# A change to a kernel

A Trainium2 kernel in raw Bass. Each change is traced through the code before it is run; then its result is given, and at the end why.

## The inputs

From the reference program:

~~~python
kernel_name = 'mk_macaron_d1_jaxref_r4_d3e0fe'
_drawn_inputs = setup_inputs
def setup_inputs(seed: int=0):
    np.random.seed(seed)
    _w = jnp.asarray
    def _L0_attn_setup():
        import jax, jax.numpy as jnp
        import numpy as np
        B_SZ, T, D_IN, H = (8, 256, 256, 256)
        key = jax.random.key(seed)
        ks = jax.random.split(key, 9)
        lim_u = 1.0 / np.sqrt(D_IN)
        return {'x': jax.random.normal(ks[0], (B_SZ, T, D_IN), dtype=jnp.float32), 'W_u': jax.random.uniform(ks[1], (H, D_IN), jnp.float32, -lim_u, lim_u), 'b_u': jax.random.uniform(ks[2], (H,), jnp.float32, -lim_u, lim_u), 'W_g': jax.random.uniform(ks[3], (H, D_IN), jnp.float32, -lim_u, lim_u), 'b_g': jax.random.uniform(ks[4], (H,), jnp.float32, -lim_u, lim_u), 'A': jnp.eye(H, dtype=jnp.float32) * 0.6, 'Bm': jax.random.normal(ks[5], (H, H), dtype=jnp.float32), 'Cm': jax.random.normal(ks[6], (H, H), dtype=jnp.float32), 'D': jax.random.normal(ks[7], (H,), dtype=jnp.float32)}
    _L0_attn_in = _L0_attn_setup()
    def _L0_ffn_setup():
        import math
        import jax, jax.numpy as jnp
        from jax import lax
        import numpy as np
        E = 16
        K = 2
        CF = 1.25
        key = jax.random.key(seed)
        k0, k1, k2, k3, k4 = jax.random.split(key, 5)
        B, S, D, H = (2, 512, 256, 256)
        scale = 0.02
        return {'x': jax.random.normal(k0, (B, S, D), dtype=jnp.float32), 'router_w': jax.random.normal(k1, (D, E), dtype=jnp.float32) * scale, 'gate_w': jax.random.normal(k2, (E, D, H), dtype=jnp.float32) * scale, 'up_w': jax.random.normal(k3, (E, D, H), dtype=jnp.float32) * scale, 'down_w': jax.random.normal(k4, (E, H, D), dtype=jnp.float32) * scale}
    _L0_ffn_in = _L0_ffn_setup()
    _d = {'L0_attn_x': _L0_attn_in['x'], 'L0_attn_W_u': _L0_attn_in['W_u'], 'L0_attn_b_u': _L0_attn_in['b_u'], 'L0_attn_W_g': _L0_attn_in['W_g'], 'L0_attn_b_g': _L0_attn_in['b_g'], 'L0_attn_A': _L0_attn_in['A'], 'L0_attn_Bm': _L0_attn_in['Bm'], 'L0_attn_Cm': _L0_attn_in['Cm'], 'L0_attn_D': _L0_attn_in['D'], 'L0_ffn_router_w': _L0_ffn_in['router_w'], 'L0_ffn_gate_w': _L0_ffn_in['gate_w'], 'L0_ffn_up_w': _L0_ffn_in['up_w'], 'L0_ffn_down_w': _L0_ffn_in['down_w']}
    _x0 = _d['L0_attn_x']
    _d['L0_attn_x'] = jax.random.normal(jax.random.fold_in(jax.random.key(seed), 1), (4, 2048, 256), dtype=_x0.dtype)
    del _x0
    return _d
def setup_inputs(seed=0):
    import zlib
    import numpy as np
    out = dict(_drawn_inputs(seed))
    spreads = {}
    factors = {'L0_attn_b_g': 3.414,
     'L0_attn_D': 3.651,
     'L0_ffn_router_w': 8.0,
     'L0_ffn_gate_w': 8.0,
     'L0_ffn_up_w': 8.0,
     'L0_ffn_down_w': 8.0}
    for name, (base, spread) in spreads.items():
        noise = np.random.default_rng([zlib.crc32(name.encode()), seed]).standard_normal(out[name].shape)
        drawn = base * np.exp(spread * noise) if base else spread * noise
        out[name] = jnp.asarray(drawn.astype(out[name].dtype))
    for name, factor in factors.items():
        out[name] = (out[name] * factor).astype(out[name].dtype)
    return out
~~~

## The kernel

This version passes the check below. Parts that the changes do not touch are left out, as marked.

~~~python
from contextlib import ExitStack
import concourse.bass as bass
from concourse import mybir
ALU = mybir.AluOpType
ACT = mybir.ActivationFunctionType
F32 = mybir.dt.float32
F32R = mybir.dt.float32r
BF16 = mybir.dt.bfloat16
U32 = mybir.dt.uint32
X = mybir.AxisListType.X
P = 128
R = 4
STEPS = 16
D = 256
C = D // P
E = 16
K = 2
TOKENS = 4 * 2048
COLS = R * P
BATCHES = 4
CHUNKS = TOKENS // STEPS // BATCHES
CAPACITY = -(-TOKENS * K * 5 // (E * 4))
REGION = TOKENS
BLOCKS = TOKENS * K // P + E
SLOTS = E * REGION + E * P
NOBODY = 1 << 20
UNDERFLOW = -104.0
EPS = 1e-5
PLAN, KEEP = 6, 7
SLOT_E = E // 2
W_COLS = 3 * D
U = 8
G = U // 2
TURNS = BLOCKS // U
SPAN = 2
LEAD = 3
LAG = 7
PAD = LAG - G
LEVELS = CHUNKS.bit_length() - 1
SQUARES = LEVELS + STEPS.bit_length() - 2
def wait(eng, sem, value):
    if not isinstance(value, int) or value > 0:
        eng.wait_ge(sem, value)
def run_steps(eng, tick, total=STEPS, first=2, split=None, done=0):
    for i in range(done, first):
        tick(i, i // 2, i % 2)
    bounds = [first // 2] + ([split // 2] if split else []) + [STEPS // 2]
    for lo, hi in zip(bounds, bounds[1:]):
        with eng.Fori(lo, hi) as t:
            for par in range(2):
                if split:
                    tick(2 * t + par, t, par, hi == split // 2)
                else:
                    tick(2 * t + par, t, par)
    for i in range(STEPS, total):
        tick(i, i // 2, i % 2)
def inside(i, lag):
    return not isinstance(i, int) or 0 <= i - lag < STEPS
def run_blocks(eng, tick, extra, first=1):
    for b in range(U * first):
        tick(b, b // U, b % U)
    with eng.Fori(first, TURNS - 1) as t:
        for u in range(U):
            tick(U * t + u, t, u)
    for u in range(U + extra):
        tick(BLOCKS - U + u, TURNS - 1 + u // U, u % U)
def groups(t, u, ahead=0):
    g = u // G + ahead
    return g % 2, t + g // 2
def is_block(b, lag):
    return not isinstance(b, int) or 0 <= b - lag < BLOCKS
def macaron(nc, x, W_u, b_u, W_g, b_g, A, Bm, Cm, Dv, router_w, gate_w, up_w, down_w, out):
    x_v = x.rearrange("b (q r i) d -> i (b q) r d", r=R, i=STEPS)
    out_v = out.rearrange("b (q r i) d -> i (b q) r d", r=R, i=STEPS)
    def dram(name, shape, dt):
        return nc.dram_tensor(name, shape, dt, kind="Internal").ap()
# ... lines 77 to 82 left out
    split_d = dram("split_d", [SLOT_E, P, 2 * C * W_COLS], F32)
    pow_d = dram("pow_d", [SQUARES, P, C * D], F32)
    xn_v = [t.rearrange("(i p r) d -> i p (r d)", p=P, r=R) for t in xn_d]
    pair_v = [t.rearrange("(i p q) d -> i p (q d)", p=P, q=R * K) for t in pair_d]
    with ExitStack() as ctx:
        def sb(name, shape, dt):
            return ctx.enter_context(nc.sbuf_tensor(name, shape, dt))
        def sem(name):
            return ctx.enter_context(nc.semaphore(name))
        def sems(name, n):
            return [sem(f"{name}{i}") for i in range(n)]
# ... lines 94 to 101 left out
        before = sb("before", [P, P], BF16)
# ... lines 103 to 156 left out
        def part(at, shape):
            n = 1
            for s in shape:
                n *= s
            names = "abcd"[:len(shape)]
            pat = f"p ({' '.join(names)}) -> p {' '.join(names)}"
            return work[:, at:at + n].rearrange(pat, **dict(zip(names, shape)))
        x_in = part(0, [2, R, D])
        pair_in = part(2048, [2, R, K, D])
        xn = part(6144, [2, R, D])
        xnT = part(8192, [C, COLS])
        sig = part(9216, [C, COLS])
# ... lines 169 to 174 left out
        pw = part(5120, [C, D])
        pwT = part(5632, [C, D])
        def ring_part(at):
            return ring[:].rearrange("p s j c w -> p (s j c w)")[:, at:at + 2 * C * COLS].rearrange(
                "p (j c n) -> p j c n", j=2, c=C)
# ... lines 180 to 191 left out
        bank = [ctx.enter_context(nc.psum_tensor(f"bank{i}", [P, 512], F32)) for i in range(8)]
# ... lines 193 to 217 left out
        shift_done = sem("shift_done")
        xn_ready = sem("xn_ready")
        xn_stored = sems("xn_stored", 2)
        xnT_in_psum = sem("xnT_in_psum")
        xnT_ready = sem("xnT_ready")
# ... lines 223 to 237 left out
        square_in_psum = sem("square_in_psum")
        square_ready = sem("square_ready")
        square_stored = sem("square_stored")
        plan_pe = sem("plan_pe")
        plan_dve = sem("plan_dve")
# ... lines 243 to 291 left out
        def phase_end(eng, k):
            eng.drain().then_inc(phase_done, 1)
            eng.wait_ge(phase_done, 5 * k)
        def wait_apart(eng, *waits):
            ready = [(sem, v if isinstance(v, int) else eng.compute_val(v)) for sem, v in waits
                     if not isinstance(v, int) or v > 0]
            eng.wait_ge(phase_done, 5)
            for sem, v in ready:
                eng.wait_ge(sem, v)
        LN_ROUTE, LN_SSM = (0, 2 * STEPS), STEPS
        XL_ROUTE, XL_SSM, XL_SECOND, XL_LAST = (16 * n * STEPS // 2 for n in range(4))
        def layernorm(dve, n, par):
            for r in range(R):
                ins = nc.vector.bn_stats(stats[:, r, :], x_in[:, par, r, :])
            ins.then_inc(stats_done, 1)
            wait_apart(dve, (stats_done, n + 1))
            for r in range(R):
                ins = nc.vector.bn_aggr(mv[:, r, :], stats[:, r, :])
            ins.then_inc(mv_done, 1)
            dve.wait_ge(mv_done, n + 1)
            wait(dve, rstd_done, n)
            nc.vector.tensor_scalar(var[:], mv[:, :, 1], EPS, None, ALU.add).then_inc(var_done, 1)
        def normalize(dve, n, par):
            wait(dve, xnT_in_psum, n - 1)
            dve.wait_ge(rstd_done, n + 1)
            for r in range(R):
                ins = nc.vector.tensor_scalar(xn[:, par, r, :], x_in[:, par, r, :], mv[:, r, 0:1],
                                              rstd[:, r:r + 1], ALU.subtract, ALU.mult)
            ins.then_inc(xn_ready, 1)
        def rstd_step(pool, n):
            pool.wait_ge(var_done, n + 1)
            wait(pool, xn_ready, n)
            nc.gpsimd.tensor_tensor(rstd[:], var[:], minus_half[:], ALU.pow).then_inc(rstd_done, 1)
        def turn_xn(pe, n, par):
            pe.wait_ge(xn_ready, n + 1)
            wait(pe, xnT_ready, n)
            for c in range(C):
                for r in range(R):
                    ins = nc.tensor.transpose(bank[c][:, r * P:(r + 1) * P],
                                              xn[:, par, r, c * P:(c + 1) * P], ident[:])
            ins.then_inc(xnT_in_psum, 1)
        def copy_xnT(act, n, users, used):
            act.wait_ge(xnT_in_psum, n + 1)
            wait(act, users, used)
            for c in range(C):
                ins = nc.scalar.copy(xnT[:, c, :], bank[c][:])
            ins.then_inc(xnT_ready, 1)
        def ends_of(h, c):
            half = BATCHES // 2
            return ends[:, c, :].rearrange("p (b n) -> p b n", b=BATCHES)[:, half * h:half * (h + 1), :]
        def level_part(h, m, width):
            half = BATCHES // 2
            return bank[4 + 2 * h + m][:, 0:half * width].rearrange("p (b n) -> p b n", b=half)
        def flat(ap):
            names = "abcd"[:len(ap.shape) - 1]
            return ap.rearrange(f"p {' '.join(names)} -> p ({' '.join(names)})")
        block = ctx.enter_context(nc.Block())
        @block.sync
        def _(sp):
            def load_x(i, t, par):
                wait(sp, xn_ready, i - 1)
                sp.dma_start(x_in[:, par], x_v[i]).then_inc(x_loaded[par], 16)
            load_x(0, 0, 0)
            for n, w in enumerate((W_u, W_g, Bm, A, Cm)):
                sp.dma_start(raw[:, n], w.rearrange("(c p) d -> p c d", p=P)).then_inc(raw_loaded, 16)
            sp.dma_start(pw[:], A.rearrange("(c p) d -> p c d", p=P)).then_inc(raw_loaded, 16)
            load_x(1, 0, 1)
            sp.dma_start(r_w[:], router_w.rearrange("(c p) e -> p c e", p=P)).then_inc(router_loaded, 16)
            for dst, b in ((bias_u, b_u), (bias_g, b_g)):
                for c in range(C):
                    sp.dma_start(dst[:, c:c + 1],
                                 b.rearrange("(c p a) -> c p a", p=P, a=1)[c]).then_inc(small_loaded, 16)
            sp.dma_start(d_row[:], Dv.rearrange("(a d) -> a d", a=1).broadcast_to([P, D])).then_inc(small_loaded, 16)
            phase_end(sp, 1)
            def load_route(i, t, par):
                if inside(i, 0):
                    if inside(i, 2):
                        load_x(i, t, par)
                        sp.wait_ge(experts_split, 8 * (i - 1))
                    e = t if par else SLOT_E + t
                    for k, w in enumerate((gate_w, up_w, down_w)):
                        sp.dma_start(raw_w[:, par, :, k * D:(k + 1) * D],
                                     w[e].rearrange("(c p) h -> p c h", p=P)).then_inc(raw_w_loaded[par], 16)
                if inside(i, 2) and par == 0:
                    sp.wait_ge(experts_split, 8 * (i - 1))
                    wait(sp, split_saved, 16 * (t - 1))
                    sp.dma_start(split_d[t - 1], flat(split_w[:])).then_inc(split_saved, 16)
            run_steps(sp, load_route, STEPS + 1, first=4)
            sp.wait_ge(split_saved, 16 * SLOT_E)
            phase_end(sp, 2)
            def load_ids(f):
                def load(b, t, u):
                    par, n = groups(t, u)
                    if u % G == 0 and (f or not isinstance(b, int) or b >= U):
                        wait_apart(sp, (ids_loaded[par], 16 * G * (f * TURNS + n)))
                    row = sp.value_load(block_r[0:1, bass.ds(b, 1)], min_val=0, max_val=SLOTS - P)
                    sp.dma_start(slot_ids[:, bass.ds(b, 1)],
                                 slot_d[f][bass.ds(row, P), :]).then_inc(ids_loaded[par], 16)
                run_blocks(sp, load, 0)
            load_ids(0)
            for par in range(2):
                sp.dma_start(x_in[:, par], x_v[par]).then_inc(x_loaded[par], 16)
            phase_end(sp, 3)
            def load_ssm(i, t, par):
                if inside(i, 2):
                    wait(sp, x1_stored[par], 16 * t)
                    sp.dma_start(x_in[:, par], x_v[i]).then_inc(x_loaded[par], 16)
                wait(sp, pair1_added, i - 1)
                sp.dma_start(flat(pair_in[:, par]), pair_v[0][i]).then_inc(pair_loaded[par], 16)
            run_steps(sp, load_ssm)
            sp.wait_ge(pair1_added, STEPS)
            for k in range(LEVELS):
                wait(sp, level_in_psum, 2 * (k - 1))
                sp.dma_start(flat(level_w[:, k % 2]), pow_d[SQUARES - LEVELS + k]).then_inc(level_loaded[k % 2], 16)
            phase_end(sp, 4)
            def second_pass(i, t, par):
                if inside(i, 0):
                    if inside(i, 2):
                        sp.wait_ge(experts_split, 8 * (E + i - 1))
                    for k, w in enumerate((gate_w, up_w, down_w)):
                        sp.dma_start(raw_chunk[:, par, k * D:(k + 1) * D],
                                     w[t, par * P:(par + 1) * P, :]).then_inc(raw_w_loaded[par], 16)
                if inside(i, 2):
                    sp.wait_ge(x2_ready, 2 * (i - 1))
                    sp.dma_start(x2_d[i - 2], flat(x_in[:, par])).then_inc(x2_stored[par], 16)
                if inside(i, 0):
                    wait(sp, ssm_in_psum, 2 * (i - 1))
                    sp.dma_start(flat(e_in[:, par]), e_d[i]).then_inc(e_loaded[par], 16)
                    if inside(i, 2):
                        wait_apart(sp, (x2_stored[par], 16 * t),
                                   (xn_ready, LN_ROUTE[1] + i - 1))
                    sp.dma_start(flat(x_in[:, par]), x1_d[i]).then_inc(x_loaded[par], 16)
            run_steps(sp, second_pass, STEPS + 2)
            for par in range(2):
                sp.wait_ge(x2_stored[par], 8 * STEPS)
            phase_end(sp, 5)
            load_ids(1)
            for par in range(2):
                sp.dma_start(flat(x_in[:, par]), x2_d[par]).then_inc(x_loaded[par], 16)
            phase_end(sp, 6)
            def last_pass(i, t, par):
                if inside(i, 2):
                    sp.wait_ge(out_ready, i - 1)
                    sp.dma_start(out_v[i - 2], x_in[:, par]).then_inc(out_stored[par], 16)
                if inside(i, 0):
                    sp.dma_start(flat(pair_in[:, par]), pair_v[1][i]).then_inc(pair_loaded[par], 16)
                    if inside(i, 2):
                        sp.wait_ge(out_stored[par], 16 * t)
                        sp.dma_start(flat(x_in[:, par]), x2_d[i]).then_inc(x_loaded[par], 16)
            run_steps(sp, last_pass, STEPS + 2)
            for par in range(2):
                sp.wait_ge(out_stored[par], 8 * STEPS)
        @block.gpsimd
        def _(pool):
            nc.gpsimd.memset(empty[:], NOBODY).then_inc(empty_ready, 1)
            nc.gpsimd.memset(ident[:], 0.0)
            nc.gpsimd.memset(ones[:], 1.0)
            nc.gpsimd.memset(upto[:], 1.0)
            nc.gpsimd.memset(ones_e[:], 1.0)
            nc.gpsimd.memset(minus_half[:], -0.5)
            nc.gpsimd.memset(done_upto[:], 0)
            nc.gpsimd.memset(seen[:, 0], 0.0)
            nc.gpsimd.memset(before[:], 1.0)
            nc.gpsimd.memset(reset[:], 1.0).then_inc(const_step, 1)
            pool.wait_ge(const_step, 1)
            nc.gpsimd.affine_select(out=ident[:], in_=ident[:], compare_op=ALU.not_equal, fill=1.0,
                                    base=0, pattern=[[-1, P]], channel_multiplier=1)
            nc.gpsimd.affine_select(out=before[:], in_=before[:], compare_op=ALU.is_gt, fill=0.0,
                                    base=0, pattern=[[1, P]], channel_multiplier=-1)
            nc.gpsimd.affine_select(out=upto[:], in_=upto[:], compare_op=ALU.is_ge, fill=0.0,
                                    base=0, pattern=[[1, E]], channel_multiplier=-1)
            nc.gpsimd.memset(reset[:, :, 0:1], 0.0)
            nc.gpsimd.iota(iota_e[:], pattern=[[1, E]], base=0, channel_multiplier=0)
            nc.gpsimd.iota(region0[:], pattern=[[REGION, E]], base=0, channel_multiplier=0,
                           allow_small_or_imprecise_dtypes=True)
            nc.gpsimd.iota(pair_no[:], pattern=[[COLS * K, STEPS], [1, R * K]], base=0,
                           channel_multiplier=R * K)
            nc.gpsimd.iota(steps128[:], pattern=[[P, REGION // P]], base=0, channel_multiplier=0,
                           allow_small_or_imprecise_dtypes=True)
            nc.gpsimd.iota(block_no[:], pattern=[[1, BLOCKS]], base=0, channel_multiplier=0,
                           allow_small_or_imprecise_dtypes=True)
            nc.gpsimd.iota(block_row[:], pattern=[[P, BLOCKS]], base=0, channel_multiplier=0,
                           allow_small_or_imprecise_dtypes=True)
            phase_end(pool, 1)
            def write_slots(f, i, par):
                wait_apart(pool, (slot_done, STEPS * f + i + 1))
                for q in range(R * K):
                    nc.gpsimd.indirect_dma_start(
                        out=slot_d[f], out_offset=bass.IndirectOffsetOnAxis(ap=slot[:, par, q:q + 1], axis=0),
                        in_=pair_cur[:, par, q:q + 1], in_offset=None).then_inc(slot_written[par], 16)
            def all_written(f):
                for par in range(2):
                    pool.wait_ge(slot_written[par], 16 * R * K * (STEPS // 2) * (f + 1))
# ... lines 485 to 488 left out
            pool.wait_ge(refilled, 16 * SLOT_E)
            run_steps(pool, lambda i, t, par: write_slots(0, i, par))
            all_written(0)
            phase_end(pool, 2)
            def experts(f):
                pool.wait_ge(xg_zero, f + 1)
                def refill(b):
                    lo, hi = (pool.value_load(done_upto[0:1, bass.ds(b - d, 1)], min_val=0, max_val=SLOT_E)
                              for d in (2 * G, G))
                    with pool.If(lo < hi):
                        with pool.Fori(lo, hi) as j:
                            wait_apart(pool, (refilled, 16 * SLOT_E * (f + 1) + 16 * j))
                            pool.dma_start(flat(ring[:, j]), split_d[j]).then_inc(refilled, 16)
                def tick(b, t, u):
                    n = BLOCKS * f + b
                    if u % G == 0 and (not isinstance(b, int) or 8 <= b <= BLOCKS):
                        refill(b)
                    if is_block(b, 0):
# ... lines 507 to 526 left out
            experts(0)
            phase_end(pool, 3)
            def ssm_input(i, t, par):
                last = 1 - par
                if inside(i, 2):
                    pool.wait_ge(gelu_done, i - 1)
                    pool.wait_ge(sig_done, i - 1)
                    nc.gpsimd.tensor_tensor(gelu[:, par], gelu[:, par], sig[:], ALU.mult).then_inc(u_done, 1)
                if inside(i, 0):
                    rstd_step(pool, LN_SSM + i)
                if inside(i, 3):
                    pool.wait_ge(e_ready, i - 2)
                    wait(pool, e_stored[last], 16 * (t - 2 + par))
                    nc.gpsimd.tensor_tensor(flat(e_sb[:, last]), flat(e_split[:, 0]).bitcast(F32),
                                            flat(e_split[:, 1]).bitcast(F32), ALU.add).then_inc(e_summed, 1)
                if inside(i, 0):
                    pool.wait_ge(xn_ready, LN_SSM + i + 1)
                    nc.gpsimd.tensor_tensor(x_in[:, par], x_in[:, par],
                                            d_row[:].unsqueeze(1).broadcast_to([P, R, D]),
                                            ALU.add).then_inc(x1_ready, 1)
                    wait_apart(pool, (x1_ready, i + 1))
                    pool.dma_start(x1_d[i], flat(x_in[:, par])).then_inc(x1_stored[par], 16)
            run_steps(pool, ssm_input, STEPS + 3, first=6)
            for par in range(2):
                pool.wait_ge(x1_stored[par], 8 * STEPS)
            phase_end(pool, 4)
            run_steps(pool, lambda i, t, par: write_slots(1, i, par))
            all_written(1)
            phase_end(pool, 5)
            experts(1)
            phase_end(pool, 6)
        @block.scalar
        def _(act):
            act.wait_ge(small_loaded, 80)
            phase_end(act, 1)
            act.wait_ge(wT_in_psum, 5)
            nc.scalar.copy(flat(wT["a"][:]), bank[3][:])
            nc.scalar.copy(flat(pwT[:]), bank[3][:])
            nc.scalar.copy(flat(wT["c"][:]), bank[4][:]).then_inc(wT_ready, 1)
            for n, name in enumerate("ugba"):
                nc.scalar.copy(flat(wT_split[name][:, 0]), bank[n][:]).then_inc(wT_rounded, 1)
            def exps_of_keys(f):
                act.wait_ge(seen_done, STEPS * (f + 1))
                nc.scalar.activation(exps[:], key[:].rearrange("p i r e -> p (i r) e"), ACT.Exp)
                nc.scalar.activation(exp2[:], key2[:], ACT.Exp).then_inc(keep_act, 1)
            def root(f, i):
                act.wait_ge(var_done, LN_ROUTE[f] + i + 1)
                nc.scalar.activation(std[:], var[:], ACT.Sqrt).then_inc(std_done, 1)
            def normalize_and_store(f, i, t, par):
                n = LN_ROUTE[f] + i
                act.wait_ge(shift_done, STEPS * f + i + 1)
                wait(act, xnT_in_psum, n - 1)
                if inside(i, 2):
                    act.wait_ge(xn_stored[par], 8 * STEPS * f + 16 * t)
                for r in range(R):
                    ins = nc.scalar.activation(xn[:, par, r, :], x_in[:, par, r, :], ACT.Identity,
                                               bias=shift[:, r:r + 1], scale=rstd[:, r:r + 1])
                ins.then_inc(xn_ready, 1)
                act.wait_ge(xn_ready, n + 1)
                act.dma_start(xn_v[f][i], flat(xn[:, par])).then_inc(xn_stored[par], 16)
            def copy_square(i):
                act.wait_ge(square_in_psum, i + 1)
                wait(act, square_stored, 16 * i)
                nc.scalar.copy(flat(pw[:]), bank[4][:])
                nc.scalar.copy(flat(pwT[:]), bank[5][:]).then_inc(square_ready, 1)
                act.wait_ge(square_ready, i + 1)
                act.dma_start(pow_d[i], flat(pwT[:])).then_inc(square_stored, 16)
            def route0(i, t, par, squares=True):
                if inside(i, 0):
                    root(0, i)
                if inside(i, 1):
                    last, tl = 1 - par, t - 1 + par
                    act.wait_ge(raw_w_loaded[last], 16 * 3 * (tl + 1))
                    if par:
                        wait(act, split_saved, 16 * t)
                        rounded_w = flat(split_w[:, 0]).bitcast(F32R)
                    else:
                        rounded_w = flat(ring[:, t - 1, 0])
                    nc.scalar.copy(rounded_w, flat(raw_w[:, last])).then_inc(rounded_in_ring, 1)
                    if squares:
                        copy_square(i - 1)
                if inside(i, 0):
                    normalize_and_store(0, i, t, par)
                    copy_xnT(act, LN_ROUTE[0] + i, logits_done, i)
            def route0_head(i, t, par, squares=True):
                route0(i, t, par, squares and not (isinstance(i, int) and i >= STEPS))
            run_steps(act, route0_head, STEPS + 1, first=4, split=SQUARES)
            copy_square(SQUARES - 1)
            act.wait_ge(square_stored, 16 * SQUARES)
            for par in range(2):
                act.wait_ge(xn_stored[par], 8 * STEPS)
            act.wait_ge(experts_split, 8 * E)
            exps_of_keys(0)
            phase_end(act, 2)
            def experts(f):
                N = BLOCKS * f
                def round_xgT(b, par):
                    act.wait_ge(xgT_in_psum, N + b + 1)
                    wait(act, gu_in_psum, N + b - 1)
                    nc.scalar.copy(xgT[:, par, 0], bank[7 * par][:, 0:D]).then_inc(xgT_rounded, 1)
                def tick(b, t, u):
                    par, last = u % 2, (u + 1) % 2
                    if is_block(b, 0):
                        act.wait_ge(gu_in_psum, N + b + 1)
                        wait(act, hid_done, N + b - 1)
                        nc.scalar.activation(act_g[:, par], bank[2 + par][:, 0:D],
                                             ACT.Silu).then_inc(act_g_done, 1)
                    if is_block(b, 1):
                        act.wait_ge(hidT_in_psum, N + b)
                        wait(act, y_in_psum, N + b - 2)
                        nc.scalar.copy(hidT[:, last, 0], bank[1 + 5 * last][:, 0:D]).then_inc(hidT_rounded, 1)
                    if is_block(b, -2):
                        round_xgT(b + 2, par)
                    if is_block(b, 2):
                        v, tv = (u - 2) % U, t - (u < 2)
                        if v % G == 0:
                            wait(act, y_stored[v // G], 16 * G * (TURNS * f + tv))
                        act.wait_ge(y_in_psum, N + b - 1)
                        nc.scalar.copy(y_sb[:, v], bank[4 + v % 2][:, 0:D]).then_inc(y_ready, 1)
                for b in range(2):
                    round_xgT(b, b)
                run_blocks(act, tick, 2)
            experts(0)
            phase_end(act, 3)
            def ssm_input(i, t, par):
                if inside(i, 1):
                    act.wait_ge(ug_in_psum, i)
                    wait(act, uT_ready, i - 2)
                    for m in range(C):
                        ins = nc.scalar.activation(gelu[:, 1 - par, m, :], bank[2 + m][:], ACT.Gelu,
                                                   bias=bias_u[:, m:m + 1])
                    ins.then_inc(gelu_done, 1)
                if inside(i, 0):
                    act.wait_ge(xnT_in_psum, LN_SSM + i + 1)
                    for c in range(C):
                        ins = nc.scalar.copy(xnT_split[:, 0, c, :], bank[c][:])
                    ins.then_inc(xnT_rounded, 1)
                if inside(i, 1):
                    wait(act, u_done, i - 1)
                    for m in range(C):
                        ins = nc.scalar.activation(sig[:, m, :], bank[4 + m][:], ACT.Sigmoid,
                                                   bias=bias_g[:, m:m + 1])
                    ins.then_inc(sig_done, 1)
                if inside(i, 2):
                    act.wait_ge(e_in_psum, i - 1)
                    wait(act, e_summed, i - 2)
                    for m in range(C):
                        ins = nc.scalar.copy(e_split[:, 0, m, :], bank[6 + m][:])
                    ins.then_inc(e_rounded, 1)
                if inside(i, 1):
                    act.wait_ge(u_done, i)
                    wait(act, e_in_psum, i - 1)
                    nc.scalar.copy(flat(uT_split[:, 0]), flat(gelu[:, 1 - par])).then_inc(uT_rounded, 1)
                if inside(i, 4):
                    act.wait_ge(e_summed, i - 3)
                    act.dma_start(e_d[i - 4], flat(e_sb[:, par])).then_inc(e_stored[par], 16)
            run_steps(act, ssm_input, STEPS + 4, first=4)
            for par in range(2):
                act.wait_ge(e_stored[par], 8 * STEPS)
            phase_end(act, 4)
            def second_pass(i, t, par):
                if inside(i, 2):
                    normalize_and_store(1, i - 2, t - 1, par)
                if inside(i, 0):
                    act.wait_ge(c_in_psum, i + 1)
                    wait(act, s_ready, i - 1)
                    for m in range(C):
                        ins = nc.scalar.copy(c_sb[:, par, m, :], bank[4 + m][:])
                    ins.then_inc(c_ready, 1)
                if inside(i, 2):
                    copy_xnT(act, LN_ROUTE[1] + i - 2, logits_done, STEPS + i - 2)
                if inside(i, 1):
                    root(1, i - 1)
                if inside(i, 0):
                    act.wait_ge(raw_w_loaded[par], 8 * STEPS * 3 + 16 * 3 * (t + 1))
                    nc.scalar.copy(ring[:, t, 0, par, :], raw_chunk[:, par]).then_inc(rounded_in_ring, 1)
            run_steps(act, second_pass, STEPS + 2, first=4)
            for par in range(2):
                act.wait_ge(xn_stored[par], 16 * STEPS)
            act.wait_ge(s_ready, STEPS)
            exps_of_keys(1)
            phase_end(act, 5)
            experts(1)
            phase_end(act, 6)
        @block.tensor
        def _(pe):
            pe.wait_ge(raw_loaded, 96)
            phase_end(pe, 1)
            for n in range(5):
                for k in range(C):
                    for m in range(C):
                        ins = nc.tensor.transpose(bank[n][:, k * D + m * P:k * D + (m + 1) * P],
                                                  raw[:, n, m, k * P:(k + 1) * P], ident[:])
                ins.then_inc(wT_in_psum, 1)
            pe.wait_ge(wT_ready, 5)
            pe.wait_ge(router_loaded, 16)
            def product(out_of, lhs, rhs, m_range=range(C)):
                for m in m_range:
                    for c in range(C):
                        ins = nc.tensor.matmul(out_of(m), lhs(c, m), rhs(c), start=(c == 0), stop=(c == C - 1))
                return ins
            def route_logits(f, i):
                pe.wait_ge(xnT_ready, LN_ROUTE[f] + i + 1)
                wait(pe, key_done, STEPS * f + i)
                for r in range(R):
                    for c in range(C):
                        ins = nc.tensor.matmul(bank[2][:, r * E:(r + 1) * E], xnT[:, c, r * P:(r + 1) * P],
                                               r_w[:, c, :], start=(c == 0), stop=(c == C - 1))
                ins.then_inc(logits_done, 1)
            def route_slots(f, i, par):
                n = STEPS * f + i
# ... lines 738 to 740 left out
                place = bank[3][:, 0:R * E].rearrange("p (r e) -> p r e", r=R)
                nc.tensor.matmul(place, before[:], either[:], start=True, stop=False)
                for r in range(R - 1):
                    nc.tensor.matmul(place[:, r + 1:, :], ones[:],
                                     either[:, r:r + 1, :].broadcast_to([P, R - 1 - r, E]),
                                     start=False, stop=False)
                nc.tensor.matmul(place, ones[:], seen[:, par].unsqueeze(1).broadcast_to([P, R, E]),
                                 start=False, stop=True).then_inc(slots_in_psum, 1)
            def route0(i, t, par, squares=True):
                if inside(i, 0):
                    turn_xn(pe, LN_ROUTE[0] + i, par)
                    if squares:
                        wait(pe, square_ready, i)
                        product(lambda m: bank[4][:, m * D:(m + 1) * D],
                                lambda c, m: pwT[:, c, m * P:(m + 1) * P], lambda c: pw[:, c, :])
                        product(lambda m: bank[5][:, m * D:(m + 1) * D],
                                lambda c, m: pw[:, c, m * P:(m + 1) * P],
                                lambda c: pwT[:, c, :]).then_inc(square_in_psum, 1)
                    route_logits(0, i)
                if inside(i, 1):
                    route_slots(0, i - 1, 1 - par)
            run_steps(pe, route0, STEPS + 1, split=SQUARES)
            def plan(f):
                at = PLAN * f
                pe.wait_ge(seen_done, STEPS * (f + 1))
                if f == 0:
                    pe.wait_ge(square_ready, SQUARES)
                else:
                    pe.wait_ge(c_ready, STEPS)
                pe.wait_ge(xnT_ready, LN_ROUTE[f] + STEPS)
                nc.tensor.matmul(bank[4][0:E, 0:1], seen[:, 0], ones[:, 0:1], start=True,
                                 stop=True).then_inc(plan_pe, 1)
                pe.wait_ge(plan_dve, at + 3)
                nc.tensor.matmul(bank[5][0:E, 0:1], upto[:], blocks_e[:], start=True,
                                 stop=True).then_inc(plan_pe, 1)
                pe.wait_ge(plan_dve, at + 5)
                nc.tensor.matmul(bank[4][0:1, 0:BLOCKS], ones_e[:], past[:], start=True, stop=True)
                nc.tensor.matmul(bank[5][0:1, D:D + BLOCKS], upto[:, SLOT_E - 1:SLOT_E], past[:], start=True, stop=True)
                nc.tensor.matmul(bank[5][0:1, 0:BLOCKS], skip_e[:], past[:], start=True,
                                 stop=True).then_inc(plan_pe, 1)
                pe.wait_ge(keep_dve, KEEP * f + 1)
                nc.tensor.matmul(bank[0][:, 0:K * E], before[:], incl[:, :, R * STEPS - 1], start=True,
                                 stop=True).then_inc(keep_pe, 1)
            def experts(f):
                N = BLOCKS * f
                pe.wait_ge(experts_split, 8 * E * (f + 1))
                def turn_xg(b, t, u):
                    pe.wait_ge(xg_loaded[u], 16 * (TURNS * f + t + 1))
                    wait(pe, xgT_ready, N + b - 1)
                    for c in range(C):
                        ins = nc.tensor.transpose(bank[7 * (u % 2)][:, c * P:(c + 1) * P],
                                                  xg[:, u, c * P:(c + 1) * P], ident[:])
                    ins.then_inc(xgT_in_psum, 1)
                def split_product(out, xT, w):
                    terms = [(c, i, j) for c in range(C) for i, j in ((0, 0), (1, 0), (0, 1))]
                    for n, (c, i, j) in enumerate(terms):
                        ins = nc.tensor.matmul(out, xT[:, i, c * P:(c + 1) * P], w(j, c),
                                               start=(n == 0), stop=(n == len(terms) - 1))
                    return ins
                expert = {}
                def load_experts(b, v, n):
                    _, e = nc.values_load_multi_w_load_instructions(
                        block_e[0:1, bass.ds(LEAD + b, n)], engines=(mybir.EngineType.PE,), min_val=0, max_val=E - 1)
                    for k in range(n):
                        expert[(v + k) % (SPAN * U)] = e[k]
                def tick(b, t, u, v):
                    par, last = u % 2, (u + 1) % 2
                    if is_block(b, 0):
                        if v == 0 and is_block(b, LEAD):
                            load_experts(b - LEAD, v - LEAD, 8)
                        elif v == 0:
                            load_experts(b, v, 5)
                        elif v % 4 == 1 and v > 1:
                            load_experts(b, v, 3 if isinstance(b, int) and b + 3 > BLOCKS - 1 else 4)
                        e = expert[v]
                        pe.wait_ge(refilled, 16 * (SLOT_E * f + 1) + 16 * e)
# ... lines 817 to 850 left out
            def split_terms(m, name, xT):
                return [(wT_split[name][:, j, c, m * P:(m + 1) * P], xT[:, i, c, :])
                        for c in range(C) for i, j in ((0, 0), (1, 0), (0, 1))]
            def sum_of(out, terms):
                for n, (lhs, rhs) in enumerate(terms):
                    ins = nc.tensor.matmul(out, lhs, rhs, start=(n == 0), stop=(n == len(terms) - 1))
                return ins
            def weight_of(name):
                return lambda c, m: wT[name][:, c, m * P:(m + 1) * P]
            def ssm_input(i, t, par):
# ... lines 861 to 870 left out
                if inside(i, 2):
# ... lines 872 to 875 left out
                    ins.then_inc(e_in_psum, 1)
            run_steps(pe, ssm_input, STEPS + 2, first=4)
            for k in range(LEVELS):
                width = CHUNKS - 2 ** k
# ... lines 880 to 890 left out
            def second_pass(i, t, par):
                last = 1 - par
                if inside(i, 0):
                    wait(pe, c_ready, i)
                    product(lambda m: bank[4 + m][:], weight_of("a"),
                            lambda c: c_sb[:, last, c, :]).then_inc(c_in_psum, 1)
                if inside(i, 2):
                    turn_xn(pe, LN_ROUTE[1] + i - 2, par)
                if inside(i, 1):
                    pe.wait_ge(s_ready, i)
                    wait(pe, x2_ready, 2 * (i - 1))
                    for r in range(R):
                        for c in range(C):
                            ins = nc.tensor.matmul(bank[6 + r // 2][:, (r % 2) * D:(r % 2 + 1) * D],
                                                   e_in[:, last, c, r * P:(r + 1) * P], wT["c"][:, c, :],
                                                   start=(c == 0), stop=(c == C - 1))
                        if r % 2 == 1:
                            ins.then_inc(ssm_in_psum, 1)
                if inside(i, 2):
                    route_logits(1, i - 2)
                if inside(i, 3):
                    route_slots(1, i - 3, last)
            run_steps(pe, second_pass, STEPS + 3, first=4)
            plan(1)
            phase_end(pe, 5)
# ... lines 916 to 918 left out
        def _(dve):
            phase_end(dve, 1)
            def rest_of(out, whole, rounded, done):
                nc.vector.tensor_tensor(out, whole, rounded.bitcast(F32), ALU.subtract).then_inc(done, 1)
# ... lines 923 to 925 left out
            def norm_stats(par, tiles):
                for r in tiles:
                    ins = nc.vector.bn_stats(stats[:, r, :], x_in[:, par, r, :])
                return ins
            def norm(f, i, par, tiles=range(R)):
                n = LN_ROUTE[f] + i
                norm_stats(par, tiles).then_inc(stats_done, 1)
                wait_apart(dve, (stats_done, n + 1))
                for r in range(R):
                    ins = nc.vector.bn_aggr(mv[:, r, :], stats[:, r, :])
                ins.then_inc(mv_done, 1)
                dve.wait_ge(mv_done, n + 1)
                nc.vector.tensor_scalar(var[:], mv[:, :, 1], EPS, None, ALU.add).then_inc(var_done, 1)
            def norm_end(f, i):
                n, k = LN_ROUTE[f] + i, STEPS * f + i
                dve.wait_ge(std_done, k + 1)
                nc.vector.reciprocal(guess[:], std[:]).then_inc(guess_done, 1)
# ... lines 943 to 945 left out
                nc.vector.scalar_tensor_tensor(out=square[:], in0=square[:], scalar=-0.5, in1=var[:],
                                               op0=ALU.mult, op1=ALU.mult).then_inc(ratio_done, 1)
                wait(dve, xn_ready, n)
                dve.wait_ge(ratio_done, k + 1)
                nc.vector.scalar_tensor_tensor(out=rstd[:], in0=square[:], scalar=1.5, in1=guess[:],
# ... lines 951 to 1005 left out
            def route0(i, t, par):
                last = 1 - par
                if inside(i, 0):
                    dve.wait_ge(x_loaded[par], XL_ROUTE + 16 * (t + 1))
                    norm(0, i, par)
                if inside(i, 2):
                    choose(0, i - 2, par)
                if inside(i, 0):
                    norm_end(0, i)
                if inside(i, 1):
                    dve.wait_ge(rounded_in_ring, i)
                    w0, w1 = ((split_w[:, k] if par else ring[:, t - 1, k]) for k in range(2))
                    nc.vector.tensor_tensor(flat(w1).bitcast(F32R), flat(raw_w[:, last]), flat(w0).bitcast(F32),
                                            ALU.subtract).then_inc(experts_split, 8)
                if inside(i, 3):
                    place(0, i - 3, t - 2 + par, last)
            run_steps(dve, route0, STEPS + 2, first=4)
            def plan(f):
                at = PLAN * f
                def step(k, ins):
                    ins.then_inc(plan_dve, 1)
                    dve.wait_ge(plan_dve, at + k)
# ... lines 1028 to 1045 left out
                def of(k):
                    return dict(out=weight[:, k].rearrange("p r i -> p i r"),
                                in1=kept[:, k].rearrange("p (r i) -> p i r", r=R),
                                scalar=0.5, op0=ALU.mult, op1=ALU.mult)
# ... lines 1050 to 1071 left out
            def routed(f):
                plan(f)
                for k in range(KEEP - 3):
                    keep(f, k)
                place(f, STEPS - 1, STEPS // 2 - 1, 1)
                for k in range(KEEP - 3, KEEP):
                    keep(f, k)
                nc.vector.memset(xg[:], 0.0).then_inc(xg_zero, 1)
            def experts(f):
                N = BLOCKS * f
                def ids_of(g):
                    return slot_ids[:, bass.ds(G * g, G)]
                def to_gather(g, par, n):
                    dve.wait_ge(ids_loaded[par], 16 * G * (TURNS * f + n + 1))
                    nc.vector.tensor_scalar(gather_ids[:, par, :], ids_of(g), 1, None,
                                            ALU.logical_shift_right).then_inc(gather_ids_done, 1)
                def rest_of_xgT(b, par):
                    dve.wait_ge(xgT_rounded, N + b + 1)
                    nc.vector.tensor_tensor(xgT[:, par, 1], bank[7 * par][:, 0:D], xgT[:, par, 0].bitcast(F32),
                                            ALU.subtract).then_inc(xgT_ready, 1)
                def tick(b, t, u):
# ... lines 1093 to 1103 left out
                    if is_block(b, 0):
                        if u % G == 0:
                            h, n = groups(t, u)
                            wait_apart(dve, (y_stored[h], 16 * G * (TURNS * f + n)))
                            nc.vector.tensor_copy(scatter_ids[:, h, :],
                                                  ids_of(2 * t + u // G)).then_inc(scatter_ids_done, 1)
                        if u % G == 2 and is_block(b, -2 * G + 2):
                            h, n = groups(t, u, 2)
                            dve.wait_ge(xgT_in_psum, N + b + 2)
# ... lines 1113 to 1126 left out
            def add_pairs(i, par, n):
                for r in range(R):
                    ins = nc.vector.scalar_tensor_tensor(
                        out=x_in[:, par, r, :], in0=pair_in[:, par, r, 0, :], scalar=weight[:, 0, r, bass.ds(i, 1)],
                        in1=x_in[:, par, r, :], op0=ALU.mult, op1=ALU.add)
                ins.then_inc(pair0_added, 1)
                dve.wait_ge(pair0_added, n + 1)
                for r in range(R):
                    ins = nc.vector.scalar_tensor_tensor(
                        out=x_in[:, par, r, :], in0=pair_in[:, par, r, 1, :], scalar=weight[:, 1, r, bass.ds(i, 1)],
                        in1=x_in[:, par, r, :], op0=ALU.mult, op1=ALU.add)
                return ins
            def ssm_input(i, t, par):
# ... lines 1140 to 1159 left out
                if inside(i, 2):
                    dve.wait_ge(uT_rounded, i - 1)
                    rest_of(flat(uT_split[:, 1]), flat(gelu[:, par]), flat(uT_split[:, 0]), uT_ready)
            run_steps(dve, ssm_input, STEPS + 3, first=4)
            dve.wait_ge(e_ready, STEPS)
            dve.wait_ge(u_done, STEPS)
# ... lines 1166 to 1179 left out
            for c in range(C):
                nc.vector.tensor_copy(c_sb[:, 1, c, P:].rearrange("p (r q) -> p r q", r=R - 1),
                                      ends[:, c, :].rearrange("p (q r) -> p r q", r=R)[:, 0:R - 1, :])
                first = c_sb[:, 1, c, 0:P].rearrange("p (b q) -> p b q", b=BATCHES)
                nc.vector.tensor_copy(first[:, :, 1:],
                                      ends[:, c, :].rearrange("p (b q r) -> p b q r", b=BATCHES, r=R)[:, :, 0:per - 1, R - 1])
                ins = nc.vector.memset(first[:, :, 0:1], 0.0)
            ins.then_inc(carry_ready, 1)
            phase_end(dve, 4)
            def second_pass(i, t, par):
                last, tl = 1 - par, t - 1 + par
                if inside(i, 4):
                    place(1, i - 4, t - 2, par)
                if inside(i, 3):
                    choose(1, i - 3, last)
                if inside(i, 1):
                    dve.wait_ge(x_loaded[last], XL_SECOND + 16 * (tl + 1))
                    for h in range(2):
                        dve.wait_ge(ssm_in_psum, 2 * (i - 1) + h + 1)
                        x_h = flat(x_in[:, last, 2 * h:2 * h + 2])
                        nc.vector.tensor_tensor(x_h, x_h, bank[6 + h][:], ALU.add).then_inc(x2_ready, 1)
                        wait_apart(dve, (x2_ready, 2 * (i - 1) + h + 1))
                        if h == 0:
                            norm_stats(last, range(0, 2))
                    norm(1, i - 1, last, range(2, R))
                    norm_end(1, i - 1)
                if inside(i, 1):
                    dve.wait_ge(rounded_in_ring, STEPS + i)
                    nc.vector.tensor_tensor(ring[:, tl, 1, last, :], raw_chunk[:, last],
                                            ring[:, tl, 0, last, :].bitcast(F32),
                                            ALU.subtract).then_inc(experts_split, 8)
                if inside(i, 0):
                    dve.wait_ge(e_loaded[par], 16 * (t + 1))
                    dve.wait_ge(c_ready, i + 1)
                    nc.vector.tensor_tensor(flat(e_in[:, par]), flat(e_in[:, par]), flat(c_sb[:, par]),
                                            ALU.add).then_inc(s_ready, 1)
            run_steps(dve, second_pass, STEPS + 3, first=4)
            routed(1)
            phase_end(dve, 5)
            experts(1)
            phase_end(dve, 6)
            def last_pass(i, t, par):
                dve.wait_ge(x_loaded[par], XL_LAST + 16 * (t + 1))
                dve.wait_ge(pair_loaded[par], 8 * STEPS + 16 * (t + 1))
                add_pairs(i, par, STEPS + i).then_inc(out_ready, 1)
            run_steps(dve, last_pass)
_INS = ['L0_attn_x', 'L0_attn_W_u', 'L0_attn_b_u', 'L0_attn_W_g', 'L0_attn_b_g', 'L0_attn_A', 'L0_attn_Bm',
        'L0_attn_Cm', 'L0_attn_D', 'L0_ffn_router_w', 'L0_ffn_gate_w', 'L0_ffn_up_w', 'L0_ffn_down_w']
_OUTS = [((4, 2048, 256), 'float32')]
def kernel(**inputs):
# ... lines 1230 to 1235 left out
    for name in _INS:
        a = _np.ascontiguousarray(inputs[name])
        arrays[f"in_{name}_dram"] = a
        args.append(nc.dram_tensor(f"in_{name}_dram", a.shape, _mybir.dt.from_np(a.dtype), kind="ExternalInput").ap())
    for i, (shape, dtype) in enumerate(_OUTS):
        dt = _mybir.dt.from_np(_np.dtype(dtype))
        args.append(nc.dram_tensor(f"out_{i}_dram", shape, dt, kind="ExternalOutput").ap())
# ... lines 1243 to 1246 left out
~~~

## The check

Each version is built for the chip and then run in the instruction-level simulator with its race detector on. The run must end, and the outputs must be finite and agree with the reference within bounds. A version can fail by a data race, a semaphore race, a deadlock, NaN or inf, wrong values, a read of memory that it has not written, or a refusal by the build. The simulator fills memory that was never written with NaN and refuses most reads of bytes that still belong to an earlier tile.

## Change 1, to the kernel above

~~~diff
--- before.py
+++ after.py
@@ -363,7 +363,12 @@
                                  b.rearrange("(c p a) -> c p a", p=P, a=1)[c]).then_inc(small_loaded, 16)
             sp.dma_start(d_row[:], Dv.rearrange("(a d) -> a d", a=1).broadcast_to([P, D])).then_inc(small_loaded, 16)
             phase_end(sp, 1)
-            def load_route(i, t, par):
+            def store_xn(f, i, par):
+                sp.dma_start(xn_v[f][i], flat(xn[:, par])).then_inc(xn_stored[par], 16)
+            def store_power(k):
+                sp.wait_ge(square_ready, k + 1)
+                sp.dma_start(pow_d[k], flat(pwT[:])).then_inc(square_stored, 16)
+            def load_route(i, t, par, squares=True):
                 if inside(i, 0):
                     if inside(i, 2):
                         load_x(i, t, par)
@@ -372,11 +377,19 @@
                     for k, w in enumerate((gate_w, up_w, down_w)):
                         sp.dma_start(raw_w[:, par, :, k * D:(k + 1) * D],
                                      w[e].rearrange("(c p) h -> p c h", p=P)).then_inc(raw_w_loaded[par], 16)
+                if inside(i, 2):
+                    if not inside(i, 0):
+                        sp.wait_ge(xn_ready, i - 1)
+                    store_xn(0, i - 2, par)
+                if inside(i, 2) and squares and not (isinstance(i, int) and i >= SQUARES):
+                    store_power(i - 2)
                 if inside(i, 2) and par == 0:
                     sp.wait_ge(experts_split, 8 * (i - 1))
                     wait(sp, split_saved, 16 * (t - 1))
                     sp.dma_start(split_d[t - 1], flat(split_w[:])).then_inc(split_saved, 16)
-            run_steps(sp, load_route, STEPS + 1, first=4)
+            run_steps(sp, load_route, STEPS + 2, first=4, split=SQUARES)
+            store_power(SQUARES - 2)
+            store_power(SQUARES - 1)
             sp.wait_ge(split_saved, 16 * SLOT_E)
             phase_end(sp, 2)
             def load_ids(f):
@@ -421,6 +434,10 @@
                         wait_apart(sp, (x2_stored[par], 16 * t),
                                    (xn_ready, LN_ROUTE[1] + i - 1))
                     sp.dma_start(flat(x_in[:, par]), x1_d[i]).then_inc(x_loaded[par], 16)
+                if inside(i, 2):
+                    if not inside(i, 0):
+                        sp.wait_ge(xn_ready, LN_ROUTE[1] + i - 1)
+                    store_xn(1, i - 2, par)
             run_steps(sp, second_pass, STEPS + 2)
             for par in range(2):
                 sp.wait_ge(x2_stored[par], 8 * STEPS)
@@ -572,7 +589,7 @@
             def root(f, i):
                 act.wait_ge(var_done, LN_ROUTE[f] + i + 1)
                 nc.scalar.activation(std[:], var[:], ACT.Sqrt).then_inc(std_done, 1)
-            def normalize_and_store(f, i, t, par):
+            def normalize_tiles(f, i, t, par):
                 n = LN_ROUTE[f] + i
                 act.wait_ge(shift_done, STEPS * f + i + 1)
                 wait(act, xnT_in_psum, n - 1)
@@ -582,15 +599,11 @@
                     ins = nc.scalar.activation(xn[:, par, r, :], x_in[:, par, r, :], ACT.Identity,
                                                bias=shift[:, r:r + 1], scale=rstd[:, r:r + 1])
                 ins.then_inc(xn_ready, 1)
-                act.wait_ge(xn_ready, n + 1)
-                act.dma_start(xn_v[f][i], flat(xn[:, par])).then_inc(xn_stored[par], 16)
             def copy_square(i):
                 act.wait_ge(square_in_psum, i + 1)
                 wait(act, square_stored, 16 * i)
                 nc.scalar.copy(flat(pw[:]), bank[4][:])
                 nc.scalar.copy(flat(pwT[:]), bank[5][:]).then_inc(square_ready, 1)
-                act.wait_ge(square_ready, i + 1)
-                act.dma_start(pow_d[i], flat(pwT[:])).then_inc(square_stored, 16)
             def route0(i, t, par, squares=True):
                 if inside(i, 0):
                     root(0, i)
@@ -606,7 +619,7 @@
                     if squares:
                         copy_square(i - 1)
                 if inside(i, 0):
-                    normalize_and_store(0, i, t, par)
+                    normalize_tiles(0, i, t, par)
                     copy_xnT(act, LN_ROUTE[0] + i, logits_done, i)
             def route0_head(i, t, par, squares=True):
                 route0(i, t, par, squares and not (isinstance(i, int) and i >= STEPS))
@@ -686,7 +699,7 @@
             phase_end(act, 4)
             def second_pass(i, t, par):
                 if inside(i, 2):
-                    normalize_and_store(1, i - 2, t - 1, par)
+                    normalize_tiles(1, i - 2, t - 1, par)
                 if inside(i, 0):
                     act.wait_ge(c_in_psum, i + 1)
                     wait(act, s_ready, i - 1)
~~~

### Trace

1. The hunks in order.
- SP helpers: `store_xn` stores `xn[:, par]` to `xn_v[f][i]` and increments `xn_stored[par]`. `store_power` waits on `square_ready`, stores `pwT` to `pow_d[k]` and increments `square_stored`. `load_route` gains `squares=True`.
- SP `load_route`: adds both stores with lag 2. The total becomes `STEPS + 2` with `split=SQUARES`, and two `store_power` calls follow the loop.
- SP `second_pass`: adds `store_xn(1, i - 2, par)` at the end of the step.
- ACT: `normalize_and_store` becomes `normalize_tiles`, losing its wait on `xn_ready` and its DMA.
- ACT `copy_square`: loses its wait on `square_ready` and its DMA.
- ACT callers in `route0` and `second_pass` are renamed.

2. Constants. `CHUNKS` = 8192/16/4 = 128, `LEVELS` = 7, `SQUARES` = 7 + 5 - 2 = 10. `run_steps(sp, load_route, 18, first=4, split=10)` gives static ticks 0..3, a loop t = 2..4 (i = 4..9, fourth argument True), a loop t = 5..7 (i = 10..15, False), then static 16 and 17 with the default True. `load_route` now accepts that fourth argument.

3. Is each power stored exactly once? i = 2, 3 store 0, 1. i = 4..9 store 2..7. i = 10..15 have `squares` False. At i = 16, 17 the test `i >= SQUARES` blocks the store. The tail stores 8 and 9. That makes ten stores and `square_stored` = 160, which matches `act.wait_ge(square_stored, 16 * SQUARES)`.

4. Does each store read the right square? ACT ticks 1..9 run `copy_square(0..8)`, and `copy_square(9)` follows its loop. `store_power(k)` waits `square_ready` >= k+1. `copy_square(k+1)` waits `square_stored` >= 16(k+1), so `pwT` cannot be overwritten before store k has landed. Power 8 stays in `pwT` during ticks 10..15; the only printed writer is `copy_square(9)`, which needs 144, meaning store 8 complete. `pwT` is `work` 5632..6143, and `pair_in` (2048..6143) shares it, but its first printed load is `load_ssm`, after ACT has waited for 160 and phase 2 has ended.

5. Do ACT and SP block each other on the squares? ACT tick i needs store i-2, issued in SP tick i. SP tick i first needs `xn_ready` >= i-1 (ACT tick i-2), `experts_split` >= 8(i-1) (DVE tick i-1, which uses the rounding of ACT tick i-1) and `square_ready` >= i-1 (`copy_square(i-2)`, ACT tick i-1). None of them is in ACT tick i. First trip: ACT tick 1 publishes square 0, SP tick 2 stores it, ACT tick 2 takes 16. Middle trip: at i = 9 ACT needs 128; SP tick 9 needs `xn_ready` 8, `experts_split` 64 and `square_ready` 8, all from ticks up to 8. DVE tick i-1 also passes through `choose`, `norm_end` and `place`, partly left out, but the change leaves those untouched.

6. Could the tail hang? ACT after its loop waits for store 8, which stands behind SP ticks 10..17. SP tick 16 needs `xn_ready` 15 and `experts_split` 120; tick 17 needs `xn_ready` 16. ACT tick 15 produces the sixteenth normalization, before `copy_square(9)`. The `split_saved` wait depends on an earlier SP DMA. So store 8 issues, `copy_square(9)` runs, `square_ready` becomes 10, store 9 issues, and PE `plan(0)` gets its `square_ready` of 10. No cycle closes.

7. Is `xn` ready at `store_xn(0, i - 2, par)`? For i = 2..15, `load_x` has already executed `wait(sp, xn_ready, i - 1)`, with value 1 at i = 2. Normalization i-2 makes the count i-1, so it is exact. At i = 16, 17 `load_x` is skipped and the new branch waits 15 and 16. The parity is that of tile i-2.

8. Can ACT overwrite `xn` while SP still reads it? `normalize_tiles(0, i, t, par)` waits `xn_stored[par]` >= 16t for i >= 2. At i = 2 that is 16, given by SP tick 2's store of tile 0. At i = 15, t = 7, it is 112, with the seventh odd store issued in SP tick 15. SP tick i's store needs only ACT tick i-2 and the step 5 waits, so no cycle. The final stores 14 and 15 come from ticks 16 and 17, giving 128 per parity, which ACT's closing wait expects.

9. Could increments of two DMAs mix on one semaphore? The Trainium skill's DMA page warns that two DMAs in flight on one semaphore let a wait pass early. Store i-2 of a parity follows normalization i-2, which waited for store i-4 of that parity. `square_stored` is chained the same way by `copy_square`. At most one DMA is in flight on each of these semaphores.

10. `split_d` now stands behind the new stores in SP tick 2t (two up to tick 8, after that only `store_xn`). ACT at i = 2t+1 waits `split_saved` >= 16t, supplied by SP tick 2t. For 2t up to 8, that tick needs `square_ready` >= 2t-1, from ACT tick 2t-1. The dependency points backward.

11. Second pass readiness. `LN_ROUTE[1]` = 32. For i = 2..15 SP executes `wait_apart(..., (xn_ready, 32 + i - 1))` before the `x_in` load, and the new store follows. Normalization i-2 raises the count to 32+i-1. At i = 2 that is 33, for tile 0. At 16 and 17 the new branch waits 47 and 48. Loop values of i take the `wait_apart` arm because `inside` returns True for a non-integer.

12. Second pass reuse. ACT tick i normalizes j = i-2 and, for j >= 2, waits `xn_stored[par]` >= 128 + 16(t-1). At i = 4 this is 144, from the first second-pass store of that parity, in SP tick 2. SP tick i-2 needs only normalization i-4, so ACT tick i is not in its path. The final count is 256 per parity, equal to `16 * STEPS`. That ACT wait precedes `phase_end(act, 5)`, so gathers of the next phase see landed rows.

13. Waits removed from ACT. Without `xn_ready` >= n+1, the following `copy_xnT` still waits `xnT_in_psum` >= n+1, which PE raises after its own `xn_ready` wait. The next write of `xn[par]` is guarded by `xnT_in_psum` and `xn_stored`. DVE keeps its own `wait(dve, xn_ready, n)` before replacing `rstd`. Without `square_ready` on ACT, the next write of `pw` waits `square_in_psum` >= i+1, and PE issued that after `square_ready` >= i. Both protections remain.

14. Are the operands legal? The copies move SBUF to DRAM with the same tensors as before. The Trainium skill's DMA page treats SP and ACT alike as HWDGE issuers. Shapes are unchanged, and dynamic DRAM indices such as `x2_d[i - 2]` are already used on SP. The added loop-dependent addresses and wait values may use more SP registers; no printed limit shows an overflow. No new buffer is allocated.

15. Weighing: counts match (160, 128, 256), each store is preceded by a wait on its producer, and each buffer reuse by a wait on its store. The riskiest access is the delayed read of `pwT` for power 8, closed by `wait(act, square_stored, 16 * i)` in `copy_square(9)`. The SP/ACT loop is closed by the lag of two ticks. The forecast is a pass, with the residual risk in builder limits on SP.

Verdict before the run: it passes the check (chance of passing: 89 in 100).

### Result

The version passed the check.

## Why change 1 passed

A near version deadlocked:

~~~text
DeadlockException: Deadlock detected!
simulate(): machine quiescent with 42 timeline(s) still parked — deadlock:
  core 0 I-11152: parked on SemWait { wait: SyncWait { sync_type: semaphore, id: 115, ant_name: Some("x_loaded0"), wait_mode: sem_ge_reg, wait_value: None, wait_reg: Some("DVE_tmp_11149") }, receive_overhead_ns: 7 }
  core 0 I-13232: parked on SemWait { wait: SyncWait { sync_type: semaphore, id: 152, ant_name: Some("square_ready"), wait_mode: sem_ge_reg, wait_value: None, wait_reg: Some("SP_tmp_99") }, receive_overhead_ns: 0 }
[cut]
~~~

From that version to this one:

~~~diff
--- before.py
+++ after.py
@@ -366,4 +366,7 @@
             def store_xn(f, i, par):
                 sp.dma_start(xn_v[f][i], flat(xn[:, par])).then_inc(xn_stored[par], 16)
+            def store_power(k):
+                sp.wait_ge(square_ready, k + 1)
+                sp.dma_start(pow_d[k], flat(pwT[:])).then_inc(square_stored, 16)
             def load_route(i, t, par, squares=True):
                 if inside(i, 0):
@@ -379,12 +382,13 @@
                         sp.wait_ge(xn_ready, i - 1)
                     store_xn(0, i - 2, par)
-                if inside(i, 2) and squares and not (isinstance(i, int) and i >= SQUARES + 2):
-                    sp.wait_ge(square_ready, i - 1)
-                    sp.dma_start(pow_d[i - 2], flat(pwT[:])).then_inc(square_stored, 16)
+                if inside(i, 2) and squares and not (isinstance(i, int) and i >= SQUARES):
+                    store_power(i - 2)
                 if inside(i, 2) and par == 0:
                     sp.wait_ge(experts_split, 8 * (i - 1))
                     wait(sp, split_saved, 16 * (t - 1))
                     sp.dma_start(split_d[t - 1], flat(split_w[:])).then_inc(split_saved, 16)
-            run_steps(sp, load_route, STEPS + 2, first=4, split=SQUARES + 2)
+            run_steps(sp, load_route, STEPS + 2, first=4, split=SQUARES)
+            store_power(SQUARES - 2)
+            store_power(SQUARES - 1)
             sp.wait_ge(split_saved, 16 * SLOT_E)
             phase_end(sp, 2)
~~~

The easiest place to break is the last power. ACT runs `copy_square(0)` to `copy_square(8)` in ticks 1 to 9, but `copy_square(SQUARES - 1)`, which is `copy_square(9)`, comes only after all of its ticks through 16. SP must therefore issue its remaining loads before it waits for `square_ready` to reach 10. The test `i >= SQUARES` with `split=SQUARES` ends in-loop stores at tick 9 (power 7). `store_power(SQUARES - 2)` and `store_power(SQUARES - 1)` come after SP tick 17.

The near version split at `SQUARES + 2` = 12, so SP tick 11 waited in the loop for `square_ready` >= 10. ACT could supply that only after its later ticks, which need the tick 12 loads that SP had not issued.

The message fits: I-13232 is parked on `square_ready` with a register value, `SP_tmp_99`, and I-11152 on `x_loaded0`, likely the DVE wait for tile 12. It prints no values, so 10 and 12 come from the code. The deciding rule comes from the code: one in-order SP stream may not wait for an increment that depends on its own later loads.

In the kernel before the change, ACT issued each power's DMA itself inside `copy_square`, so SP never waited on `square_ready`.

On a chip. No chip run of this version is shown, and a pass in the simulator leaves that open.

The trace in hindsight. Step 6 decided it: the tail stands behind ticks 10 to 17, and `copy_square(9)` follows ACT's ticks. Step 3's ten stores, 160, recount correctly.

Step 12 is false in "SP tick i-2 needs only normalization i-4": that tick also waits for `experts_split`, `x2_ready`, `ssm_in_psum` and `x2_stored`. Its 144 and 256 hold.

Step 15 is false in "The SP/ACT loop is closed by the lag of two ticks": the near version had that lag too; moving power 9 to the tail closes it. Power 8 moved with it, but its in-loop wait in tick 10, for `square_ready` >= 9, is met by ACT tick 9.

Step 5 leaned on `choose`, `norm_end` and `place`, of which only part of `norm_end` is printed. The pass settles for the simulator the register doubt of step 14.

To carry over. When a store moves to another engine's loop, find where its producer issues the last item: if that lies after the producer's loop, check that the new waiter has already issued every load that loop needs.
